# Attention loop of `attend`: value products moved one key tile later, with a fourth probabilities buffer

A Trainium2 kernel in raw Bass, reviewed for correctness before it was run.

## The reference

~~~python
import numpy as np
import jax
import jax.numpy as jnp
def _softmax(x, axis=-1):
    return jax.nn.softmax(x, axis=axis)
def _gelu(x):
    return jax.nn.gelu(x, approximate=True)
def _silu(x):
    return jax.nn.silu(x)
def _sigmoid(x):
    return jax.nn.sigmoid(x)
def _layernorm(x, axis=-1, eps=1e-05):
    m = jnp.mean(x, axis=axis, keepdims=True)
    v = jnp.var(x, axis=axis, keepdims=True)
    return (x - m) / jnp.sqrt(v + eps)
def _scatter_add(tgt, idx, src, axis=0):
    return tgt.at[idx].add(src)
def _segment_sum(src, seg, n):
    return jax.ops.segment_sum(src, seg, n)
kernel_name = 'mk_xattn_ffn_d2_seqx_r4_227c76'
def setup_inputs(seed: int=0):
    np.random.seed(seed)
    _w = jnp.asarray
    def _rec_inputs():
        import jax
        import jax.numpy as jnp
        _rk = jax.random.key(seed)
        x = -0.0002928 + 1 * jax.random.normal(jax.random.fold_in(_rk, 1), (1, 2048, 256), jnp.float32)
        _lenS = 2048 - jax.random.randint(jax.random.fold_in(_rk, 7), (1,), 0, max(1, 2048 // 4) + 1, jnp.int32)
        _lenS2 = 1601 - jax.random.randint(jax.random.fold_in(_rk, 8), (1,), 0, max(1, 1601 // 4) + 1, jnp.int32)
        _ctx_1024P = jax.random.normal(jax.random.fold_in(_rk, 11), (1, 16, 256), jnp.float32)
        _ctx_1024c = jax.random.dirichlet(jax.random.fold_in(_rk, 511), 0.3 * jnp.ones((16,), jnp.float32), (1, 1601))
        _ctx_1024t = jnp.einsum('bsk,bkd->bsd', _ctx_1024c, _ctx_1024P)
        _ctx_1024t = _ctx_1024t * jax.lax.rsqrt(jnp.mean(jnp.square(_ctx_1024t)) + 1e-12) * 0.953939
        ctx_1024 = -1.39393e-06 + 0.999914 * (_ctx_1024t + 0.3 * jax.random.normal(jax.random.fold_in(_rk, 611), (1, 1601, 256), jnp.float32))
        _validS = jnp.arange(2048)[None, :] < _lenS[:, None]
        _validS2 = jnp.arange(1601)[None, :] < _lenS2[:, None]
        _causal = jnp.tril(jnp.ones((2048, 2048), dtype=bool))
        mask_BxS2_ik0 = jnp.where(jnp.broadcast_to(_validS2[:, :], (1, 1601)), 0, 1).astype(jnp.int32)
        return (x, ctx_1024, mask_BxS2_ik0)
    x, ctx_1024, mask_BxS2_ik0 = _rec_inputs()
    def _L0_xattn_setup():
        import jax, jax.numpy as jnp
        import numpy as np
        B, SQ, SKV, D, H = (2, 512, 512, 256, 16)
        W = D // H
        def _heads(x):
            b, s, _ = x.shape
            return x.reshape(b, s, H, W).transpose(0, 2, 1, 3)
        key = jax.random.key(seed)
        ks = jax.random.split(key, 10)
        s = 1.0 / np.sqrt(D)
        return {'x_q': jax.random.normal(ks[0], (B, SQ, D), jnp.float32), 'x_k': jax.random.normal(ks[1], (B, SKV, D), jnp.float32), 'x_v': jax.random.normal(ks[2], (B, SKV, D), jnp.float32), 'mask': jax.random.randint(ks[3], (B, SKV), 0, 2, jnp.int32), 'Wq': jax.random.normal(ks[4], (D, D), jnp.float32) * s, 'bq': jnp.zeros((D,), jnp.float32), 'Wk': jax.random.normal(ks[5], (D, D), jnp.float32) * s, 'bk': jnp.zeros((D,), jnp.float32), 'Wv': jax.random.normal(ks[6], (D, D), jnp.float32) * s, 'bv': jnp.zeros((D,), jnp.float32)}
    _L0_xattn_all = _L0_xattn_setup()
    _L0_xattn_in = {k: v for k, v in _L0_xattn_all.items() if k in ('Wq', 'bq', 'Wk', 'bk', 'Wv', 'bv')}
    del _L0_xattn_all
    def _L0_ffn_setup():
        import math
        import jax, jax.numpy as jnp
        import numpy as np
        B, T, D, H, E, K, S = (4, 1024, 256, 512, 16, 2, 2)
        ROUTE_SCALE = 1.0
        def _swiglu(x, w1, w3, w2):
            return jax.nn.silu(x @ w1) * (x @ w3) @ w2
        key = jax.random.key(seed)
        ks = jax.random.split(key, 9)
        s = 0.02
        return {'x': jax.random.normal(ks[0], (B, T, D), jnp.float32), 'gate_w': jax.random.normal(ks[1], (D, E), jnp.float32) * s, 'gate_b': jnp.zeros((E,), jnp.float32), 'ew1': jax.random.normal(ks[2], (E, D, H), jnp.float32) * s, 'ew3': jax.random.normal(ks[3], (E, D, H), jnp.float32) * s, 'ew2': jax.random.normal(ks[4], (E, H, D), jnp.float32) * s, 'sw1': jax.random.normal(ks[5], (S, D, H), jnp.float32) * s, 'sw3': jax.random.normal(ks[6], (S, D, H), jnp.float32) * s, 'sw2': jax.random.normal(ks[7], (S, H, D), jnp.float32) * s}
    _L0_ffn_all = _L0_ffn_setup()
    _L0_ffn_in = {k: v for k, v in _L0_ffn_all.items() if k in ('gate_w', 'gate_b', 'ew1', 'ew3', 'ew2', 'sw1', 'sw3', 'sw2')}
    del _L0_ffn_all
    def _L1_xattn_setup():
        import jax, jax.numpy as jnp
        import numpy as np
        DIM = 256
        SCALE_DIM = 4
        QK_DIM = DIM // SCALE_DIM
        B, S = (4, 1024)
        key = jax.random.key(seed)
        ks = jax.random.split(key, 8)
        std = 1.0 / np.sqrt(DIM)
        return {'q': jax.random.normal(ks[0], (B, S, DIM), jnp.float32), 'k': jax.random.normal(ks[1], (B, S, DIM), jnp.float32), 'v': jax.random.normal(ks[2], (B, S, DIM), jnp.float32), 'Wq': jax.random.normal(ks[3], (QK_DIM, DIM), jnp.float32) * std, 'bq': jnp.zeros((QK_DIM,), jnp.float32), 'Wk': jax.random.normal(ks[4], (QK_DIM, DIM), jnp.float32) * std, 'bk': jnp.zeros((QK_DIM,), jnp.float32), 'Wv': jax.random.normal(ks[5], (DIM, DIM), jnp.float32) * std, 'bv': jnp.zeros((DIM,), jnp.float32)}
    _L1_xattn_all = _L1_xattn_setup()
    _L1_xattn_in = {k: v for k, v in _L1_xattn_all.items() if k in ('Wq', 'bq', 'Wk', 'bk', 'Wv', 'bv')}
    del _L1_xattn_all
    def _L1_ffn_setup():
        import jax, jax.numpy as jnp
        import numpy as np
        EPS = 1e-05
        def rmsnorm(x):
            var = jnp.mean(jnp.square(x), axis=-1, keepdims=True)
            return x * jax.lax.rsqrt(var + 1e-06)
        def activation_quant(x):
            scale = 127.0 / jnp.clip(jnp.max(jnp.abs(x), axis=-1, keepdims=True), EPS, None)
            return jnp.clip(jnp.round(x * scale), -128, 127) / scale
        def weight_quant(w):
            scale = 1.0 / jnp.clip(jnp.mean(jnp.abs(w)), EPS, None)
            return jnp.clip(jnp.round(w * scale), -1, 1) / scale
        def bitlinear(x, w, b):
            xn = rmsnorm(x)
            xq = xn + jax.lax.stop_gradient(activation_quant(xn) - xn)
            wq = w + jax.lax.stop_gradient(weight_quant(w) - w)
            return jnp.einsum('bsi,oi->bso', xq, wq) + b
        key = jax.random.key(seed)
        k1, k2, k3 = jax.random.split(key, 3)
        B, S, D, H = (4, 512, 256, 1024)
        x = jax.random.normal(k1, (B, S, D), dtype=jnp.float32)
        w1 = jax.random.normal(k2, (H, D), dtype=jnp.float32) * D ** (-0.5)
        b1 = jnp.zeros((H,), dtype=jnp.float32)
        w2 = jax.random.normal(k3, (D, H), dtype=jnp.float32) * H ** (-0.5)
        b2 = jnp.zeros((D,), dtype=jnp.float32)
        return {'x': x, 'w1': w1, 'b1': b1, 'w2': w2, 'b2': b2}
    _L1_ffn_all = _L1_ffn_setup()
    _L1_ffn_in = {k: v for k, v in _L1_ffn_all.items() if k in ('w1', 'b1', 'w2', 'b2')}
    del _L1_ffn_all
    return {'x': x, 'ctx_1024': ctx_1024, 'mask_BxS2_ik0': mask_BxS2_ik0, 'L0_xattn_Wq': _L0_xattn_in['Wq'], 'L0_xattn_bq': _L0_xattn_in['bq'], 'L0_xattn_Wk': _L0_xattn_in['Wk'], 'L0_xattn_bk': _L0_xattn_in['bk'], 'L0_xattn_Wv': _L0_xattn_in['Wv'], 'L0_xattn_bv': _L0_xattn_in['bv'], 'L0_ffn_gate_w': _L0_ffn_in['gate_w'], 'L0_ffn_gate_b': _L0_ffn_in['gate_b'], 'L0_ffn_ew1': _L0_ffn_in['ew1'], 'L0_ffn_ew3': _L0_ffn_in['ew3'], 'L0_ffn_ew2': _L0_ffn_in['ew2'], 'L0_ffn_sw1': _L0_ffn_in['sw1'], 'L0_ffn_sw3': _L0_ffn_in['sw3'], 'L0_ffn_sw2': _L0_ffn_in['sw2'], 'L1_xattn_Wq': _L1_xattn_in['Wq'], 'L1_xattn_bq': _L1_xattn_in['bq'], 'L1_xattn_Wk': _L1_xattn_in['Wk'], 'L1_xattn_bk': _L1_xattn_in['bk'], 'L1_xattn_Wv': _L1_xattn_in['Wv'], 'L1_xattn_bv': _L1_xattn_in['bv'], 'L1_ffn_w1': _L1_ffn_in['w1'], 'L1_ffn_b1': _L1_ffn_in['b1'], 'L1_ffn_w2': _L1_ffn_in['w2'], 'L1_ffn_b2': _L1_ffn_in['b2']}
def reference(x, ctx_1024, mask_BxS2_ik0, L0_xattn_Wq, L0_xattn_bq, L0_xattn_Wk, L0_xattn_bk, L0_xattn_Wv, L0_xattn_bv, L0_ffn_gate_w, L0_ffn_gate_b, L0_ffn_ew1, L0_ffn_ew3, L0_ffn_ew2, L0_ffn_sw1, L0_ffn_sw3, L0_ffn_sw2, L1_xattn_Wq, L1_xattn_bq, L1_xattn_Wk, L1_xattn_bk, L1_xattn_Wv, L1_xattn_bv, L1_ffn_w1, L1_ffn_b1, L1_ffn_w2, L1_ffn_b2):
    import jax
    import jax.numpy as jnp
    def _L0_xattn_ref(x_q, x_k, x_v, mask, Wq, bq, Wk, bk, Wv, bv):
        import jax, jax.numpy as jnp
        import numpy as np
        B, SQ, SKV, D, H = (2, 512, 512, 256, 16)
        W = D // H
        def _heads(x):
            b, s, _ = x.shape
            return x.reshape(b, s, H, W).transpose(0, 2, 1, 3)
        q = _heads(x_q @ Wq.T + bq)
        k = _heads(x_k @ Wk.T + bk)
        v = _heads(x_v @ Wv.T + bv)
        scores = jnp.einsum('bhqw,bhkw->bhqk', q, k) / np.sqrt(W).astype(np.float32)
        m = mask[:, None, None, :].astype(scores.dtype)
        scores = scores - 10000.0 * (1.0 - m)
        p = jax.nn.softmax(scores, axis=-1)
        h = jnp.einsum('bhqk,bhkw->bhqw', p, v)
        return h.transpose(0, 2, 1, 3).reshape(x_q.shape[0], x_q.shape[1], D)
    def _L0_ffn_ref(x, gate_w, gate_b, ew1, ew3, ew2, sw1, sw3, sw2):
        import math
        import jax, jax.numpy as jnp
        import numpy as np
        B, T, D, H, E, K, S = (4, 1024, 256, 512, 16, 2, 2)
        ROUTE_SCALE = 1.0
        def _swiglu(x, w1, w3, w2):
            return jax.nn.silu(x @ w1) * (x @ w3) @ w2
        Bx, Tx, Dx = x.shape
        flat = x.reshape(-1, Dx)
        N = flat.shape[0]
        n_experts = gate_w.shape[1]
        logits = flat @ gate_w
        scores = jax.nn.softmax(logits.astype(jnp.float32), -1) + gate_b
        _, topi = jax.lax.top_k(scores, K)
        weights = jnp.take_along_axis(logits, topi, axis=-1) * ROUTE_SCALE
        weights = weights.astype(flat.dtype)
        capacity = math.ceil(N * K / n_experts * 1.25)
        def per_expert(gid, w1, w3, w2):
            match = topi == gid
            assigned = match.any(-1)
            w_tok = jnp.sum(jnp.where(match, weights, 0.0), -1)
            wm = jnp.where(assigned, w_tok, -jnp.inf)
            vals, idx = jax.lax.top_k(wm, capacity)
            valid = assigned[idx]
            xs = flat[idx]
            y = _swiglu(xs, w1, w3, w2) * jnp.where(valid, vals, 0.0)[:, None]
            return (idx, y)
        idxs, ys = jax.vmap(per_expert)(jnp.arange(n_experts), ew1, ew3, ew2)
        out = jnp.zeros_like(flat).at[idxs.reshape(-1)].add(ys.reshape(-1, Dx))
        shared = jax.vmap(lambda w1, w3, w2: _swiglu(flat, w1, w3, w2))(sw1, sw3, sw2)
        out = out + shared.mean(0)
        return out.reshape(Bx, Tx, Dx)
    def _L1_xattn_ref(q, k, v, Wq, bq, Wk, bk, Wv, bv):
        import jax, jax.numpy as jnp
        import numpy as np
        DIM = 256
        SCALE_DIM = 4
        QK_DIM = DIM // SCALE_DIM
        B, S = (4, 1024)
        scale = jnp.asarray(np.sqrt(QK_DIM), q.dtype)
        qp = jnp.einsum('bsd,ed->bse', q, Wq) + bq
        kp = jnp.einsum('bsd,ed->bse', k, Wk) + bk
        vp = jnp.einsum('bsd,ed->bse', v, Wv) + bv
        z = jnp.einsum('bqe,bke->bqk', qp, kp)
        z = jax.nn.sigmoid(z / scale)
        return jnp.einsum('bqk,bkd->bqd', z, vp)
    def _L1_ffn_ref(x, w1, b1, w2, b2):
        import jax, jax.numpy as jnp
        import numpy as np
        EPS = 1e-05
        def rmsnorm(x):
            var = jnp.mean(jnp.square(x), axis=-1, keepdims=True)
            return x * jax.lax.rsqrt(var + 1e-06)
        def activation_quant(x):
            scale = 127.0 / jnp.clip(jnp.max(jnp.abs(x), axis=-1, keepdims=True), EPS, None)
            return jnp.clip(jnp.round(x * scale), -128, 127) / scale
        def weight_quant(w):
            scale = 1.0 / jnp.clip(jnp.mean(jnp.abs(w)), EPS, None)
            return jnp.clip(jnp.round(w * scale), -1, 1) / scale
        def bitlinear(x, w, b):
            xn = rmsnorm(x)
            xq = xn + jax.lax.stop_gradient(activation_quant(xn) - xn)
            wq = w + jax.lax.stop_gradient(weight_quant(w) - w)
            return jnp.einsum('bsi,oi->bso', xq, wq) + b
        h = bitlinear(x, w1, b1)
        h = jax.nn.gelu(h, approximate=False)
        return bitlinear(h, w2, b2)
    x = x + _L0_xattn_ref(_layernorm(x, axis=-1), ctx_1024, ctx_1024, mask_BxS2_ik0, L0_xattn_Wq, L0_xattn_bq, L0_xattn_Wk, L0_xattn_bk, L0_xattn_Wv, L0_xattn_bv)
    x = x + _L0_ffn_ref(_layernorm(x, axis=-1), L0_ffn_gate_w, L0_ffn_gate_b, L0_ffn_ew1, L0_ffn_ew3, L0_ffn_ew2, L0_ffn_sw1, L0_ffn_sw3, L0_ffn_sw2)
    x = x + _L1_xattn_ref(_layernorm(x, axis=-1), ctx_1024, ctx_1024, L1_xattn_Wq, L1_xattn_bq, L1_xattn_Wk, L1_xattn_bk, L1_xattn_Wv, L1_xattn_bv)
    x = x + _L1_ffn_ref(_layernorm(x, axis=-1), L1_ffn_w1, L1_ffn_b1, L1_ffn_w2, L1_ffn_b2)
    return x
_drawn_inputs = setup_inputs
def setup_inputs(seed=0):
    import zlib
    import numpy as np
    out = dict(_drawn_inputs(seed))
    spreads = {'L0_xattn_bq': (0.0, 0.8),
     'L0_xattn_bk': (0.0, 2.0),
     'L0_xattn_bv': (0.0, 0.1),
     'L0_ffn_gate_b': (0.0, 0.8),
     'L1_xattn_bq': (0.0, 0.352),
     'L1_xattn_bk': (0.0, 0.1),
     'L1_xattn_bv': (0.0, 0.1),
     'L1_ffn_b1': (0.0, 2.0),
     'L1_ffn_b2': (0.0, 2.0)}
    factors = {'L0_ffn_gate_w': 8.0,
     'L0_ffn_ew1': 8.0,
     'L0_ffn_ew3': 8.0,
     'L0_ffn_ew2': 8.0,
     'L0_ffn_sw1': 8.0,
     'L0_ffn_sw3': 8.0,
     'L0_ffn_sw2': 8.0,
     'L1_ffn_w1': 44.347,
     'L1_ffn_w2': 38.409}
    for name, (base, spread) in spreads.items():
        noise = np.random.default_rng([zlib.crc32(name.encode()), seed]).standard_normal(out[name].shape)
        drawn = base * np.exp(spread * noise) if base else spread * noise
        out[name] = jnp.asarray(drawn.astype(out[name].dtype))
    for name, factor in factors.items():
        out[name] = (out[name] * factor).astype(out[name].dtype)
    return out
~~~

## The kernel before

This version passed the check below.

Parts that the change does not touch are left out, as marked.

~~~python
from contextlib import ExitStack
import concourse.bass as bass
from concourse import mybir
F32 = mybir.dt.float32
BF16 = mybir.dt.bfloat16
I32 = mybir.dt.int32
U32 = mybir.dt.uint32
ALU = mybir.AluOpType
ACT = mybir.ActivationFunctionType
AX = mybir.AxisListType
P = 128
BANK = 512
N = 2048
D = 256
DC = D // P
NT = N // P
S = 1601
KT = -(-S // P)
TAIL = S - (KT - 1) * P
EPS_LN = 1e-5
H = 16
W = D // H
GROUPS = 4
HG = H // GROUPS
QB = N // BANK
STEPS = GROUPS * QB
QT = BANK // P
HEAD_PE = 32
THIRDS_K = (0, 1, 0, 2, 0, 1)
THIRDS_Q = (0, 0, 1, 0, 2, 1)
ROWS_PROD = W * len(THIRDS_K)
ROWS_MASKED = ROWS_PROD + 2
ROWS_ALL = ROWS_MASKED + 3
Q_LOAD = 16 * len(THIRDS_Q)
MASK_RAW = 10000.0 * W ** 0.5
SCORE_SCALE = W ** -0.5
WHOLE = S // BANK
REST = S - WHOLE * BANK
RING = 4
CHUNKS_QT = HG * WHOLE + 1
CHUNKS = QT * CHUNKS_QT
BANKS = 3
PLACES = KT * HG
LEAD = 24
def key_rows(t):
    return P if t < KT - 1 else TAIL
def sub(flat, start, count):
    return flat[:, bass.ds(start, count)]
class Memory:
    def __init__(self, nc, scope):
        self.nc, self.scope = nc, scope
    def sb(self, name, shape, dt=F32):
        return self.scope.enter_context(self.nc.sbuf_tensor(name, shape, dt))
    def ps(self, name, shape, dt=F32):
        return self.scope.enter_context(self.nc.psum_tensor(name, shape, dt))
    def sem(self, name):
        return self.scope.enter_context(self.nc.semaphore(name))
def make_identity(pool, ident, zeroed, made):
    pool.memset(ident[:, :], 0.0).then_inc(zeroed, 1)
    pool.wait_ge(zeroed, 1)
    pool.affine_select(out=ident[:, :], in_=ident[:, :], compare_op=ALU.not_equal, fill=1.0, base=0,
                       pattern=[[-1, P]], channel_multiplier=1).then_inc(made, 1)
def load_step_queries(sp, q_aug, q_parts_dram, count, done):
    for r, i in enumerate(THIRDS_Q):
        sp.dma_start(
            q_aug[W * r:W * (r + 1), bass.ds(count % RING * (HG * BANK), HG * BANK)].rearrange("p (h n) -> p h n", h=HG),
            q_parts_dram[i, bass.ds(count // QB * (HG * W), HG * W), bass.ds(count % QB * BANK, BANK)
                         ].rearrange("(h w) n -> w h n", h=HG)
        ).then_inc(done, 16)
def project(nc, a, keep, x_tok, q_parts_dram, k_parts_dram):
    with ExitStack() as scope:
        m = Memory(nc, scope)
        ctxT = m.sb("ctxT", [P, DC, S])
        wq, wk, wv = (m.sb(f"w{c}_0", [P, DC, D]) for c in "qkv")
        bq, bk = m.sb("bq_col", [P, DC]), m.sb("bk_col", [P, DC])
        bv = m.sb("bv_rows", [P, D])
        mask_i = m.sb("mask_int", [1, S], I32)
        mask_raw = mask_i[:, :].bitcast(F32)
        mask_hi = m.sb("mask_hi", [1, S], BF16)
        mask_lo = m.sb("mask_lo", [1, S], BF16)
        normed = m.sb("normed", [P, NT, D])
        norm = Norm(m, "ln1", normed)
        normedT = m.sb("normedT", [P, DC, N])
# ... lines 84 to 95 left out
        FILLS_T = DC * (NT // 4)
        PIECES = [(which, mm, n0, min(width, n0 + BANK)) for which, width in (("k", S), ("q", N))
                  for mm in range(DC) for n0 in range(0, width, BANK)]
        PIECES_K = sum(piece[0] == "k" for piece in PIECES)
        FIRST_K = PIECES_K // DC
# ... lines 101 to 103 left out
        def _(sp):
# ... lines 105 to 121 left out
            for j, (which, mm, n0, n1) in enumerate(PIECES):
                sp.wait_ge(split, j + 1)
                dram = k_parts_dram if which == "k" else q_parts_dram
                sp.dma_start(dram[:, mm * P:(mm + 1) * P, n0:n1].rearrange("i p n -> p i n"), thirds[j % 4][:, :, 0:n1 - n0]
                             ).then_inc(thirds_out[j % 4], 16)
# ... lines 127 to 158 left out
        def _(pe):
            fills = 0
            def take_bank():
                if fills >= 4:
                    seen = fills - 3
                    if seen <= n_act:
                        pe.wait_ge(bank_free_act, seen)
                    else:
                        pe.wait_ge(bank_free_act, n_act)
                        pe.wait_ge(bank_free_dve, seen - n_act)
                return bank[fills % 4]
            pe.wait_ge(ident_made, 1)
            for g in range(NT // 4):
# ... lines 172 to 179 left out
            for j, (which, mm, n0, n1) in enumerate(PIECES):
                src, w = (normedT, wq) if which == "q" else (ctxT, wk)
                if j == 0:
                    pe.wait_ge(ctx_in, 16)
# ... lines 184 to 202 left out
        def _(act):
# ... lines 204 to 214 left out
            for j, (which, mm, n0, n1) in enumerate(PIECES):
                bias = bq if which == "q" else bk
                act.wait_ge(bank_full, fills + 1)
                if j >= 2:
# ... lines 219 to 222 left out
                               bias=bias[:, mm:mm + 1])
                act.activation(thirds[j % 4][:, 0, 0:n1 - n0], bank[fills % 4][:, 0:n1 - n0], ACT.Identity,
                               bias=bias[:, mm:mm + 1]).then_inc(bank_free_act, 1)
                fills += 1
        @block.vector
        def _(dve):
            norm.on_vector(dve, x_tok, lambda g: dve.wait_ge(x_in[g], 16))
            dve.wait_ge(mask_in, 16)
            dve.tensor_scalar(mask_raw, mask_i[:, :], MASK_RAW, -MASK_RAW, ALU.mult, ALU.add).then_inc(mask_split, 1)
            dve.wait_ge(mask_split, 1)
            dve.tensor_copy(mask_hi[:, :], mask_raw).then_inc(mask_split, 1)
            dve.wait_ge(mask_split, 2)
            dve.tensor_tensor(mask_lo[:, :], mask_raw, mask_hi[:, :], ALU.subtract).then_inc(mask_split, 1)
            for j, (_, _, n0, n1) in enumerate(PIECES):
                whole = full[j % 2][:, 0:n1 - n0]
                t0, t1, t2 = (thirds[j % 4][:, i, 0:n1 - n0] for i in range(3))
                dve.wait_ge(bank_free_act, FILLS_T + j + 1)
                dve.tensor_tensor(whole, whole, t0, ALU.subtract).then_inc(steps, 1)
                dve.wait_ge(steps, 2 * j + 1)
                dve.tensor_copy(t1, whole).then_inc(steps, 1)
                dve.wait_ge(steps, 2 * j + 2)
                dve.tensor_tensor(t2, whole, t1, ALU.subtract).then_inc(split, 1)
            dve.wait_ge(bv_in, 16)
            dve.wait_ge(values_set, 1)
            for t in range(KT):
                rows = key_rows(t)
                f = n_act + t
                dve.wait_ge(bank_full, f + 1)
                dve.tensor_tensor(keep["values"][0:rows, :, t, :, 0:W],
                                  bank[f % 4][0:rows, 0:D].rearrange("p (g h w) -> p g h w", g=GROUPS, h=HG),
                                  bv[0:rows, :].rearrange("p (g h w) -> p g h w", g=GROUPS, h=HG),
                                  ALU.add).then_inc(bank_free_dve, 1)
def attend(nc, keep, x_tok, q_parts_dram):
    with ExitStack() as scope:
        m = Memory(nc, scope)
        q_aug = keep["q_aug_flat"]
        k_flat = keep["k_aug"][:, :, :].rearrange("p h n -> p (h n)")
        values = keep["values_flat"]
        ident, ident_bf = keep["ident"], keep["ident_bf"]
        vals = m.sb("group_values", [P, KT, HG, HEAD_PE])
        probs = [m.sb(f"probs{i}", [P, HG, BANK]) for i in range(3)]
        acc_sb = m.sb("acc_sb", [P, BANK])
        max_part = m.sb("max_part", [P, QT, HG, WHOLE + 1])
        max_raw = m.sb("max_raw", [P, QT, HG])
        max_rest = m.sb("max_rest", [P, QT, HG])
        max_thirds = m.sb("max_thirds", [P, QT, 3, HG], BF16)
        max_rows = m.sb("max_rows", [3 * HG, BANK], BF16)
        recip = m.sb("recip", [P, QT, HG])
        head_out = m.sb("head_out", [P, QT, HG, W])
        scores = [m.ps(f"scores{i}", [P, 2, BANK]) for i in range(2)]
        ring = [m.ps(f"ring{i}", [P, BANK]) for i in range(BANKS)]
        acc = m.ps("acc", [P, BANK])
        score_free = m.sem("score_free")
        q_in = keep["q_in"]
        score_ready = m.sem("score_ready")
        probs_free = m.sem("probs_free")
        ring_free = m.sem("ring_free")
        ring_ready = m.sem("ring_ready")
        acc_free = m.sem("acc_free")
        thirds_ready = m.sem("thirds_ready")
        added = m.sem("added")
        max_placed = m.sem("max_placed")
        vals_ready = m.sem("vals_ready")
        max_chain = m.sem("max_chain")
        out_chain = m.sem("out_chain")
        CHAIN_MAX = 4
        HALF = KT // 2 + 1
        SUMS_AT = 2 * HG + 2
        ROWS_LATER = 6
        def is_first(it):
            return isinstance(it, int) and it == 0
        def is_last(it):
            return isinstance(it, int) and it == STEPS - 1
        def entries_of(it, ahead):
            taken = 0 if is_first(it) else LEAD
            plan = [(1, c) for c in range(taken, CHUNKS)] if ahead >= 1 else []
            complete = len(plan)
            plan += [(2, c) for c in range(LEAD)] if ahead >= 2 else []
            if ahead >= 1:
                plan.insert(min(complete + ROWS_LATER, len(plan)), "rows")
            if not is_first(it):
                plan.insert(min(SUMS_AT, len(plan)), "sums")
            return plan
        BEFORE_FIRST = CHUNKS + 1
        IN_FIRST = len(entries_of(0, 2))
        IN_STEP = CHUNKS + 2
        assert IN_STEP % BANKS == 0
        def entries_before(it):
            if is_first(it):
                return BEFORE_FIRST
            if is_last(it):
                return entries_before(STEPS - 2) + len(entries_of(STEPS - 2, 1))
            return IN_STEP * it + BEFORE_FIRST + IN_FIRST - IN_STEP
        def bank_of(it, n):
            return ring[(entries_before(it if isinstance(it, int) else 1) + n) % BANKS]
        def sums_turned(it):
            return 1 if is_last(it) else SUMS_AT + 1
        ENTRIES = entries_before(STEPS - 1) + len(entries_of(STEPS - 1, 0)) + 1
        def chunk_products(c):
            qt, part = divmod(c, CHUNKS_QT)
            if part < CHUNKS_QT - 1:
                return [(qt, part // WHOLE, part % WHOLE * BANK, BANK, 0)]
            return [(qt, h, WHOLE * BANK, REST, h * REST) for h in range(HG)]
        block = scope.enter_context(nc.Block())
        @block.tensor
        def _(pe):
            pe.sem_inc(probs_free, 3)
            pe.sem_inc(score_ready, 1)
            def max_chunk(bank, it, c):
                for qt, h, k0, n, at in chunk_products(c):
                    last = pe.matmul(bank[:, at:at + n],
                                     q_aug[0:ROWS_MASKED, bass.ds(it % RING * (HG * BANK) + h * BANK + qt * P, P)],
                                     k_flat[0:ROWS_MASKED, bass.ds(it // QB * (HG * S) + h * S + k0, n)],
                                     start=True, stop=True)
                last.then_inc(ring_ready, 1)
            def turn_rows(bank, count):
                pe.wait_ge(thirds_ready, count + 1)
                rows = bank[:, :].bitcast(BF16)
                for qt in range(QT):
                    last = pe.transpose(rows[0:3 * HG, qt * P:(qt + 1) * P],
                                        max_thirds[:, qt, :, :].rearrange("p a b -> p (a b)"), ident_bf[:, :])
                last.then_inc(ring_ready, 1)
            def turn_sums(bank, count):
                pe.wait_ge(acc_free, count + 2)
                for qt in range(QT):
                    last = pe.transpose(bank[:, qt * P:(qt + 1) * P], acc_sb[:, qt * P:(qt + 1) * P], ident[:, :])
                last.then_inc(ring_ready, 1)
            def score(it, t, h):
                pair, j = divmod(h, 2)
                rows = key_rows(t % KT)
                if j == 0:
                    pe.wait_ge(score_free, 2 * KT * it + 2 * t + pair + 1)
                at = it + t // KT
                last = pe.matmul(scores[pair][0:rows, j, :],
                                 k_flat[0:ROWS_ALL, bass.ds(at // QB * (HG * S) + h * S + t % KT * P, rows)],
                                 q_aug[0:ROWS_ALL, bass.ds(at % RING * (HG * BANK) + h * BANK, BANK)],
                                 start=True, stop=True)
                if j == 1:
                    last.then_inc(score_ready, 1)
            def weigh(it, t):
                rows = key_rows(t)
                pe.wait_ge(score_free, 2 * KT * it + 2 * t + 4)
                if t == 0:
                    pe.wait_ge(vals_ready, 2 * it + 1)
                    pe.wait_ge(acc_free, it + 1)
                if t == HALF:
                    pe.wait_ge(vals_ready, 2 * it + 2)
                slot = 2 if t == KT - 1 else t % 2
                for h in range(HG):
                    last = pe.matmul(acc[HEAD_PE * h:HEAD_PE * (h + 1), :], vals[0:rows, t, h, :],
                                     probs[slot][0:rows, h, :], start=(t == 0), stop=(t == KT - 1),
                                     tile_position=(0, HEAD_PE * h))
                last.then_inc(probs_free, 1)
            def fill(it, entry, n):
                pe.wait_ge(ring_free, entries_before(it) + n + 1)
                bank = bank_of(it, n)
                if entry == "sums":
                    turn_sums(bank, it - 1)
                elif entry == "rows":
                    turn_rows(bank, it + 1)
                else:
                    ahead, c = entry
                    if entry == (2, 0):
                        pe.wait_ge(q_in, Q_LOAD * (it + 3))
                    max_chunk(bank, it + ahead, c)
            def step(it, ahead):
                entries = entries_of(it, ahead)
                rate = max(len(entries), IN_STEP)
                done = 0
                for t in range(KT):
                    if t == KT - 1 and ahead >= 1:
                        pe.wait_ge(max_placed, 16 * it + 32)
                    for h in range(HG):
                        if t < KT - 1 or ahead >= 1:
                            score(it, t + 1, h)
                        due = min(len(entries), -(-(HG * t + h + 1) * rate // PLACES))
                        for n in range(done, due):
                            fill(it, entries[n], n)
                        done = due
                        if h == (1 if ahead == 2 else HG - 1):
                            weigh(it, t)
            pe.wait_ge(q_in, Q_LOAD)
            for c in range(CHUNKS):
                pe.wait_ge(ring_free, c + 1)
                max_chunk(ring[c % BANKS], 0, c)
            pe.wait_ge(q_in, 2 * Q_LOAD)
            pe.wait_ge(ring_free, CHUNKS + 1)
            turn_rows(ring[CHUNKS % BANKS], 0)
            pe.wait_ge(max_placed, 16)
            for h in range(HG):
                score(0, 0, h)
            pe.wait_ge(keep["rest_in"], 16 * len(THIRDS_K) * (GROUPS - 1))
            step(0, 2)
            with pe.Fori(1, STEPS - 2) as it:
                step(it, 2)
            step(STEPS - 2, 1)
            step(STEPS - 1, 0)
            pe.wait_ge(ring_free, ENTRIES)
            turn_sums(ring[(ENTRIES - 1) % BANKS], STEPS - 1)
        @block.scalar
        def _(act):
            act.sem_inc(score_free, 2)
            act.sem_inc(acc_free, 1)
            def copy_sums(count):
                act.wait_ge(probs_free, KT * count + KT + 3)
                if not is_first(count):
                    act.wait_ge(ring_ready, entries_before(count) + sums_turned(count))
                act.activation(acc_sb[:, :], acc[:, :], ACT.Copy).then_inc(acc_free, 1)
            def step(it, ahead):
                for t in range(KT):
                    rows = key_rows(t)
                    slot = 2 if t == KT - 1 else t % 2
                    back = {0: 1, 1: 2, KT - 1: 3}.get(t, t + 2)
                    act.wait_ge(probs_free, KT * it + back)
                    for pair in range(2):
                        act.wait_ge(score_ready, 2 * KT * it + 2 * t + pair + 2)
                        act.activation(probs[slot][0:rows, 2 * pair:2 * pair + 2, :], scores[pair][0:rows, :, :],
                                       ACT.Exp, scale=SCORE_SCALE).then_inc(score_free, 1)
                    if t == 0 and not is_first(it):
                        copy_sums(it - 1)
            step(0, 2)
            with act.Fori(1, STEPS - 2) as it:
                step(it, 2)
            step(STEPS - 2, 1)
            step(STEPS - 1, 0)
            copy_sums(STEPS - 1)
        @block.gpsimd
        def _(pool):
            def place_values(count, half):
                lo, hi = (0, HALF) if half == 0 else (HALF, KT)
                if not is_first(count):
                    pool.wait_ge(probs_free, KT * (count - 1) + hi + 3)
                pool.tensor_copy(vals[:, lo:hi, :, :].rearrange("p t h w -> p (t h w)"),
                                 values[:, bass.ds(count // QB * (KT * HG * HEAD_PE) + lo * (HG * HEAD_PE),
                                                   (hi - lo) * HG * HEAD_PE)]).then_inc(vals_ready, 1)
            place_values(0, 0)
            place_values(0, 1)
            with pool.Fori(1, STEPS) as it:
                place_values(it, 0)
                place_values(it, 1)
        @block.vector
        def _(dve):
            dve.sem_inc(ring_free, BANKS)
            def reduce_chunk(bank, c):
                qt, part = divmod(c, CHUNKS_QT)
                if part < CHUNKS_QT - 1:
                    h, k = divmod(part, WHOLE)
                    dve.tensor_reduce(max_part[:, qt, h, k:k + 1], bank[:, :], AX.X, ALU.max).then_inc(ring_free, 1)
                else:
                    dve.tensor_reduce(max_part[:, qt, :, WHOLE],
                                      bank[:, 0:HG * REST].rearrange("p (h n) -> p h n", h=HG), AX.X, ALU.max
                                      ).then_inc(ring_free, 1)
            def copy_rows(bank, count):
                if not is_first(count):
                    dve.wait_ge(max_placed, 16 * count)
                dve.tensor_copy(max_rows[:, :], bank[:, :].bitcast(BF16)[0:3 * HG, 0:BANK]).then_inc(ring_free, 1)
            th = [max_thirds[:, :, i, :] for i in range(3)]
            raw, rest = max_raw[:, :, :], max_rest[:, :, :]
            def split_maxima(count, reduced, part):
                if part == 0:
                    dve.wait_ge(ring_free, reduced + BANKS)
                    dve.tensor_reduce(raw, max_part[:, :, :, :], AX.X, ALU.max).then_inc(max_chain, 1)
                    dve.wait_ge(max_chain, CHAIN_MAX * count + 1)
                    return
                if part == 1:
                    dve.tensor_scalar(th[0], raw, -1.0, None, ALU.mult).then_inc(max_chain, 1)
                    return
                dve.wait_ge(max_chain, CHAIN_MAX * count + part)
                if part == 2:
# ... lines 492 to 508 left out
            def step(it, ahead):
                entries = entries_of(it, ahead)
                base = entries_before(it)
                split_from = max([n for n, e in enumerate(entries) if isinstance(e, tuple) and e[0] == 1], default=None)
                for n, entry in enumerate(entries):
                    dve.wait_ge(ring_ready, base + n + 1)
                    bank = bank_of(it, n)
                    if entry == "sums":
                        divide_sums(bank, it - 1)
                    elif entry == "rows":
                        copy_rows(bank, it + 1)
                    else:
                        reduce_chunk(bank, entry[1])
                    if n > 0 and entries[n - 1] == "sums" or entry == "sums" and n == len(entries) - 1:
                        add_sums(it - 1, base + (n if entry != "sums" else n + 1))
                    if ahead >= 1 and n >= split_from:
                        parts = [n - split_from] if ahead == 2 else range(5) if n == split_from else []
                        for part in parts:
                            if part < 5:
# ... lines 528 to 535 left out
            step(0, 2)
            with dve.Fori(1, STEPS - 2) as it:
                step(it, 2)
            step(STEPS - 2, 1)
            step(STEPS - 1, 0)
            dve.wait_ge(ring_ready, ENTRIES)
            divide_sums(ring[(ENTRIES - 1) % BANKS], STEPS - 1)
            add_sums(STEPS - 1, ENTRIES)
        @block.sync
        def _(sp):
# ... lines 546 to 548 left out
            def place(count):
                at = entries_of(count - 1, 1 if is_last(count) else 2).index("rows") if not is_first(count) else 0
                sp.wait_ge(ring_free, (entries_before(count - 1) + at if not is_first(count) else CHUNKS) + 1 + BANKS)
                sp.dma_start(
                    q_aug[ROWS_MASKED:ROWS_ALL, bass.ds(count % RING * (HG * BANK), HG * BANK)],
# ... lines 554 to 558 left out
            place(1)
            with sp.Fori(1, STEPS - RING + 1) as it:
                sp.wait_ge(score_ready, 2 * KT * it + 1)
                load_queries(it + RING - 1)
                place(it + 1)
            for count in range(STEPS - RING + 2, STEPS):
                place(count)
            sp.wait_ge(max_placed, 16 * STEPS)
E = 16
F = 512
FC = F // P
GATE_PE = P // (N // BANK)
SHARED = 2
TOP = 2
CAP = -(-N * TOP * 5 // (E * 4))
CAP_TILES = -(-CAP // P)
SLOTS = E * CAP
CHUNK_TOK = N // (P // E)
NCH = N // CHUNK_TOK
KEY_BITS = 16
KEY_ABOVE = 131072.0
C_SUM, C_BEFORE = 0, P
C_BASE = 2 * P
C_EXPERT = C_BASE + 1
C_DUMMY = C_EXPERT + E
C_ALL = C_DUMMY + TOP * NT
def shape_constants(np):
# ... lines 586 to 593 left out
    for k in range(TOP):
        c[:, C_DUMMY + k * NT:C_DUMMY + (k + 1) * NT] = SLOTS + k * N + t
    return c
NORM_GROUP = 4
NORM_GROUPS = NT // NORM_GROUP
class Norm:
# ... lines 600 to 616 left out
    def _stats_of(self, g):
        return 1 + 2 * NORM_GROUP * (g + 1)
    def normalize(self, dve, x_tok, g):
        part = slice(NORM_GROUP * g, NORM_GROUP * (g + 1))
# ... lines 621 to 639 left out
def route_and_share(nc, a, keep, x_tok, normed, slots_in_dram, route):
    with ExitStack() as scope:
# ... lines 642 to 684 left out
        UB = SHARED * FC
        BLOCKS = N // BANK
        KEYS_AT = 6
        EVENTS = []
        for blk_ in range(BLOCKS):
            for u_ in range(UB):
                EVENTS.append(("up", UB * blk_ + u_))
                if u_ == 1 and blk_ > 0:
                    EVENTS.append(("down", blk_ - 1))
        EVENTS.append(("down", BLOCKS - 1))
        SEARCH_FROM = ("up", KEYS_AT + 1)
        ROUNDS = 2 * KEY_BITS
        def rounds_of(event):
            first = 0
            for e in EVENTS[EVENTS.index(SEARCH_FROM):]:
                if e == event:
                    return first
                first += 2 if e[0] == "up" else 2 * (BANK // P)
            return -ROUNDS
        SEARCH_END = next(e for e in EVENTS if rounds_of(e) >= 0 and
                          rounds_of(e) + (2 if e[0] == "up" else 2 * (BANK // P)) >= ROUNDS)
        OFFS_AT = SEARCH_END
        TURN_AT = EVENTS[EVENTS.index(SEARCH_END) + 2]
# ... lines 708 to 739 left out
        def _(pe):
# ... lines 741 to 789 left out
            for event in EVENTS:
                kind, n = event
                (unit if kind == "up" else down)(n, rounds_of(event))
                if event == ("up", 0):
                    pe.wait_ge(gated_copied, 1)
# ... lines 795 to 815 left out
        def _(act):
            norm.on_scalar(act, 0)
            for f in range(DC * NT // 4):
                g, c = divmod(f, DC)
                if c == 0 and g + 1 < NORM_GROUPS:
                    norm.on_scalar(act, g + 1)
                act.wait_ge(t_full, f + 1)
# ... lines 823 to 834 left out
        def _(dve):
# ... lines 836 to 841 left out
            def over_experts(x):
                return x[:, :].rearrange("p (t o) -> p t o", o=1).broadcast_to([P, NT, E])
            def over_tokens(x):
                return x.rearrange("p (o e) -> p o e", o=1).broadcast_to([P, NT, E])
            def unit(n):
                dve.wait_ge(silu_done, n + 1)
# ... lines 848 to 887 left out
            def lay_keys():
                for s in range(2):
# ... lines 890 to 892 left out
                    if s == 0:
                        link(dve.tensor_copy(lo_tok[:, s], v))
                    else:
                        dve.tensor_copy(lo_tok[:, s], v).then_inc(keys_ready, 1)
            def take_keys():
# ... lines 898 to 906 left out
            def end_round(n):
                if not 0 <= n < ROUNDS:
                    return
                step = 2.0 ** (KEY_BITS - 1 - n % KEY_BITS)
                dve.wait_ge(summed, n + 1)
# ... lines 912 to 915 left out
                if n == ROUNDS - 1:
                    rank()
                else:
                    count_keys(n + 1)
            def lower_keys():
# ... lines 921 to 968 left out
            for event in EVENTS:
                kind, n = event
                if ungated is not None:
                    unit(ungated)
                    ungated = None
# ... lines 974 to 984 left out
                if kind == "up":
                    for j in range(2):
                        end_round(first_round + j)
                    ungated = n
                else:
                    for tt in range(BANK // P):
                        for j in range(2):
# ... lines 992 to 999 left out
def run_experts(nc, a, keep, slots_in_dram, slots_out_dram):
    with ExitStack() as scope:
# ... lines 1002 to 1020 left out
        TAIL_CAP = CAP - (CAP_TILES - 1) * P
# ... lines 1022 to 1024 left out
        def expert_slots(dram, e, t):
            return dram[bass.ds(e * CAP + t * P, sizes[t]), :]
        @block.sync
        def _(sp):
# ... lines 1029 to 1055 left out
        def _(pe):
            def turn_rows(e, i, r):
                pe.wait_ge(rows_in[i], 16 * CAP_TILES * (r + 1))
                if not isinstance(e, int) or e > 0:
                    pe.wait_ge(rowsT_ready, DC * e)
                for c in range(DC):
# ... lines 1062 to 1137 left out
QK = 64
ZQ = 256
ZB = N // ZQ
ZT = ZQ // P
HID = 1024
HC = HID // P
RMS_EPS, QUANT_EPS = 1e-6, 1e-5
ROUND = 12582912.0
LEVELS = 127.0
class Quantization:
    def __init__(self, m):
        self.norm = Norm(m, "ln4", m.sb("ln4_normed", [P, NT, D]))
        self.squares = m.sb("normed_squares", [P, NORM_GROUP * D])
        self.eps = m.sb("rms_eps", [P, 1])
        self.ssq, self.big, self.root, self.factor, self.back = (
            m.sb(f"quant_{n}", [P, NT]) for n in ("ssq", "big", "root", "factor", "back"))
        self.eps_set, self.big_done = m.sem("rms_eps_set"), m.sem("big_done")
        self.squared, self.rooted = m.sem("normed_squared"), m.sem("normed_rooted")
# ... lines 1156 to 1183 left out
    def hold(self, dve, w_mean, g):
        dve.wait_ge(self.rooted, g + 1)
        dve.wait_ge(self.big_done, g + 1)
        part = slice(NORM_GROUP * g, NORM_GROUP * (g + 1))
        scales(dve, lambda ins: self.link(dve, ins), self.root[:, part], self.big[:, part], self.back[:, part],
               self.factor[:, part], w_mean[:, 0:1])
        for t in range(NORM_GROUP * g, NORM_GROUP * (g + 1)):
# ... lines 1191 to 1195 left out
        dve.tensor_scalar(tiles, tiles, ROUND + LEVELS, ROUND - LEVELS - 1, ALU.min, ALU.max).then_inc(self.held, 1)
def scales(dve, link, root, big, back, factor, w_mean):
    link(dve.reciprocal(root, root))
    link(dve.tensor_tensor(back, big, root, ALU.mult))
    link(dve.tensor_scalar(back, back, QUANT_EPS, 1.0 / LEVELS, ALU.max, ALU.mult))
    link(dve.reciprocal(factor, back))
    link(dve.tensor_tensor(factor, factor, root, ALU.mult))
    link(dve.tensor_scalar(back, back, w_mean, None, ALU.mult))
def combine_and_attend(nc, a, keep, x_tok, slots_out_dram, route, ternary, quant):
    with ExitStack() as scope:
# ... lines 1206 to 1231 left out
        Z_AHEAD = len(z_bank) - 1
        def z_bank_of(i, t):
            n = KT * i + t
            return z_bank[n if n <= Z_AHEAD else (n - Z_AHEAD - 1) % Z_AHEAD]
        assert (2 * KT - Z_AHEAD - 1) % Z_AHEAD == 0
        FILLS_K = -(-S // BANK)
        FILLS_V = KT
        FILLS_T = DC * NT // 4
        FILLS_Q = N // BANK
# ... lines 1241 to 1264 left out
        def _(pe):
            fills = 0
            def take_bank():
                if fills >= 4:
                    seen = fills - 3
                    pe.wait_ge(by_act, min(seen, FILLS_K) + max(0, seen - FILLS_K - FILLS_V))
                    if seen > FILLS_K:
                        pe.wait_ge(by_dve, min(seen - FILLS_K, FILLS_V))
                return bank[fills % 4]
            pe.wait_ge(kin, 48)
            for n0 in range(0, S, BANK):
# ... lines 1276 to 1310 left out
            def score(b, i, t):
                rows = key_rows(t)
                pe.wait_ge(z_done, KT * b + t + 1)
                pe.matmul(z_bank_of(i, t)[0:rows, 0:ZQ], kT[:, t * P:t * P + rows], qT[:, bass.ds(b * ZQ, ZQ)],
                          start=True, stop=True).then_inc(z_ready, 1)
            def weigh(b, i, k):
                tt, t = divmod(k, KT)
                rows = key_rows(t)
# ... lines 1319 to 1326 left out
            def block_step(b, i):
                for t in range(KT):
                    score(b, i, t)
                    for j in range(ZT):
                        weigh(b - 1, 1 - i, ZT * t + j)
            for t in range(KT):
                score(0, 0, t)
# ... lines 1334 to 1337 left out
            for k in range(ZT * KT):
                weigh(ZB - 1, 1, k)
        @block.scalar
        def _(act):
# ... lines 1342 to 1381 left out
        def _(dve):
# ... lines 1383 to 1426 left out
            for g in range(NORM_GROUPS):
                for b in range(blocks * g, blocks * (g + 1)):
                    add_out(b)
                    if g and b == blocks * g:
                        quant.hold(dve, ternary["w_mean"], g - 1)
                dve.wait_ge(o_done, ZT * blocks * (g + 1) + 2)
                quant.stats_and_norm(dve, x_tok, g)
            quant.hold(dve, ternary["w_mean"], NORM_GROUPS - 1)
def feed_forward(nc, a, keep, x_tok, ternary, quant, out):
    with ExitStack() as scope:
# ... lines 1437 to 1446 left out
        q2T = [m.sb(f"q2T_{i}", [P, HC, P], BF16) for i in range(2)]
        ssq, big, root, factor, back = (m.sb(f"hidden_{n}", [P, NT]) for n in ("ssq", "big", "root", "factor", "back"))
        pre = [m.ps(f"pre{i}", [P, 2, BANK]) for i in range(2)]
        turn = [m.ps(f"fturn{i}", [P, 2 * BANK], BF16) for i in range(2)]
# ... lines 1451 to 1464 left out
        GT = 4
# ... lines 1466 to 1483 left out
        def _(pe):
# ... lines 1485 to 1504 left out
            def turn_hidden(t, i):
                pe.wait_ge(q2_ready, t + 1)
                if not isinstance(t, int) or t >= 2:
                    pe.wait_ge(q2T_ready, t - 1)
                for c in range(HC):
# ... lines 1510 to 1567 left out
        def _(dve):
# ... lines 1569 to 1580 left out
            def bias(t, i):
                dve.wait_ge(pre_ready, t + 1)
                dve.scalar_tensor_tensor(h[:, bass.ds(t, 1), :].rearrange("p o (a n) -> p (o a) n", a=2), pre[i][:, :, :],
                                         quant.back[:, bass.ds(t, 1)], b1[:, :].rearrange("p (a n) -> p a n", a=2),
                                         ALU.mult, ALU.add).then_inc(pre_read, 1)
            def largest(t):
# ... lines 1587 to 1598 left out
            dve.wait_ge(h_seen, NT)
            scales(dve, link, root[:, :], big[:, :], back[:, :], factor[:, :], w_mean[:, 1:2])
            def quantize(t, i):
                if not isinstance(t, int) or t >= 2:
                    dve.wait_ge(q2_ready, t - 1)
                hv = h[:, bass.ds(t, 1), :].rearrange("p o d -> p (o d)")
# ... lines 1605 to 1608 left out
            def finish(t, i):
                dve.wait_ge(y_ready, t + 1)
                xv = x_tok[:, bass.ds(t, 1), :].rearrange("p o d -> p (o d)")
                dve.scalar_tensor_tensor(xv, y_bank[i][:, 0:D], back[:, bass.ds(t, 1)], xv, ALU.mult, ALU.add
                                         ).then_inc(y_done, 1)
            dve.wait_ge(b2_added, NT)
# ... lines 1615 to 1622 left out
def build(nc, a, out):
    q_parts_dram = nc.dram_tensor("q_parts", (3, D, N), BF16, kind="Internal").ap()
    k_parts_dram = nc.dram_tensor("k_parts", (3, D, S), BF16, kind="Internal").ap()
    with ExitStack() as scope:
# ... lines 1627 to 1643 left out
        slots_in = nc.dram_tensor("slots_in", (SLOTS + TOP * N, D), F32, kind="Internal").ap()
        slots_out = nc.dram_tensor("slots_out", (SLOTS, D), F32, kind="Internal").ap()
# ... lines 1646 to 1662 left out
def kernel(**inputs):
# ... lines 1664 to 1700 left out
    for name, a in laid.items():
        a = _np.ascontiguousarray(a)
        arrays[f"in_{name}"] = a
        aps[name] = nc.dram_tensor(f"in_{name}", a.shape, _mybir.dt.from_np(a.dtype), kind="ExternalInput").ap()
    out = nc.dram_tensor("out_x", (1, N, D), F32, kind="ExternalOutput").ap()
    build(nc, aps, out)
    r = _run(nc, [arrays], core_ids=[0])
    return r.results[0]["out_x"]
~~~

## The change

The change lets the TensorE run each tile's value product one key tile after that tile's exponentials, so the product no longer waits on ScalarE work that has just been issued. The last tile of a step is weighed at the start of the next step, and a closing `weigh(STEPS - 1, KT - 1)` drains the pipeline. Three rotating probabilities buffers plus one kept for the last tile hold the extra tile in flight. The ScalarE waits on `probs_free` and the place of `copy_sums` are shifted to match.

~~~diff
--- before.py
+++ after.py
@@ -39,8 +39,9 @@
 RING = 4
 CHUNKS_QT = HG * WHOLE + 1
 CHUNKS = QT * CHUNKS_QT
 BANKS = 3
+SLOT_LAST = 3
 PLACES = KT * HG
 LEAD = 24
 def key_rows(t):
     return P if t < KT - 1 else TAIL
@@ -259,9 +260,9 @@
         k_flat = keep["k_aug"][:, :, :].rearrange("p h n -> p (h n)")
         values = keep["values_flat"]
         ident, ident_bf = keep["ident"], keep["ident_bf"]
         vals = m.sb("group_values", [P, KT, HG, HEAD_PE])
-        probs = [m.sb(f"probs{i}", [P, HG, BANK]) for i in range(3)]
+        probs = [m.sb(f"probs{i}", [P, HG, BANK]) for i in range(SLOT_LAST + 1)]
         acc_sb = m.sb("acc_sb", [P, BANK])
         max_part = m.sb("max_part", [P, QT, HG, WHOLE + 1])
         max_raw = m.sb("max_raw", [P, QT, HG])
         max_rest = m.sb("max_rest", [P, QT, HG])
@@ -317,8 +318,10 @@
             return ring[(entries_before(it if isinstance(it, int) else 1) + n) % BANKS]
         def sums_turned(it):
             return 1 if is_last(it) else SUMS_AT + 1
         ENTRIES = entries_before(STEPS - 1) + len(entries_of(STEPS - 1, 0)) + 1
+        def slot_of(t):
+            return SLOT_LAST if t == KT - 1 else t % SLOT_LAST
         def chunk_products(c):
             qt, part = divmod(c, CHUNKS_QT)
             if part < CHUNKS_QT - 1:
                 return [(qt, part // WHOLE, part % WHOLE * BANK, BANK, 0)]
@@ -366,9 +369,9 @@
                     pe.wait_ge(vals_ready, 2 * it + 1)
                     pe.wait_ge(acc_free, it + 1)
                 if t == HALF:
                     pe.wait_ge(vals_ready, 2 * it + 2)
-                slot = 2 if t == KT - 1 else t % 2
+                slot = slot_of(t)
                 for h in range(HG):
                     last = pe.matmul(acc[HEAD_PE * h:HEAD_PE * (h + 1), :], vals[0:rows, t, h, :],
                                      probs[slot][0:rows, h, :], start=(t == 0), stop=(t == KT - 1),
                                      tile_position=(0, HEAD_PE * h))
@@ -399,9 +402,12 @@
                         for n in range(done, due):
                             fill(it, entries[n], n)
                         done = due
                         if h == (1 if ahead == 2 else HG - 1):
-                            weigh(it, t)
+                            if t > 0:
+                                weigh(it, t - 1)
+                            elif not is_first(it):
+                                weigh(it - 1, KT - 1)
             pe.wait_ge(q_in, Q_LOAD)
             for c in range(CHUNKS):
                 pe.wait_ge(ring_free, c + 1)
                 max_chunk(ring[c % BANKS], 0, c)
@@ -416,8 +422,9 @@
             with pe.Fori(1, STEPS - 2) as it:
                 step(it, 2)
             step(STEPS - 2, 1)
             step(STEPS - 1, 0)
+            weigh(STEPS - 1, KT - 1)
             pe.wait_ge(ring_free, ENTRIES)
             turn_sums(ring[(ENTRIES - 1) % BANKS], STEPS - 1)
         @block.scalar
         def _(act):
@@ -430,17 +437,17 @@
                 act.activation(acc_sb[:, :], acc[:, :], ACT.Copy).then_inc(acc_free, 1)
             def step(it, ahead):
                 for t in range(KT):
                     rows = key_rows(t)
-                    slot = 2 if t == KT - 1 else t % 2
-                    back = {0: 1, 1: 2, KT - 1: 3}.get(t, t + 2)
+                    slot = slot_of(t)
+                    back = {0: 1, 1: 1, 2: 2, KT - 1: 3}.get(t, t + 1)
                     act.wait_ge(probs_free, KT * it + back)
                     for pair in range(2):
+                        if (t, pair) == (1, 1) and not is_first(it):
+                            copy_sums(it - 1)
                         act.wait_ge(score_ready, 2 * KT * it + 2 * t + pair + 2)
                         act.activation(probs[slot][0:rows, 2 * pair:2 * pair + 2, :], scores[pair][0:rows, :, :],
                                        ACT.Exp, scale=SCORE_SCALE).then_inc(score_free, 1)
-                    if t == 0 and not is_first(it):
-                        copy_sums(it - 1)
             step(0, 2)
             with act.Fori(1, STEPS - 2) as it:
                 step(it, 2)
             step(STEPS - 2, 1)
~~~

## The check

The check is the build for the chip, then a run in the instruction-level simulator with its race detector on. The run must end, and the outputs must be finite and agree with the reference within bounds. The ways it can end:

A. it passes
B. a data race: two accesses to the same memory (SBUF, PSUM or DRAM) that nothing orders, a PSUM bank conflict among them
C. a semaphore race: a wait that different increments can meet, or an increment or clear that is not ordered with a wait and can change what the wait sees
D. deadlock or hang: instructions wait on each other for ever, whether the build finds the cycle, the simulator stops, or the run times out
E. NaN or inf turns up in an output or on the way
F. wrong values: finite, but they differ from the reference by more than the check allows
G. a read of memory that was never written or still holds another tile's data, or an access out of bounds
H. the build refuses the kernel: no space, an operand or instruction that the hardware rules do not allow, or a check of the builder such as low-precision accumulation
I. the chip stops the program with an error

## The review, before the run

Sizes: KT = 13, STEPS = 16, HG = 4, PLACES = 52, IN_STEP = 54, SUMS_AT = 10, HALF = 7.

**Probabilities slots: safe.** `probs_free` starts at 3, so it reads 13·it + t + 4 once `weigh(it, t)` is done.
- For t = 3..11 the slot's earlier reader is `weigh(it, t-3)`, which gives 13·it + t + 1. That equals the default `t + 1`.
- t = 1 and t = 2 reuse the slots of the previous step's tiles 10 and 11, giving 1 and 2. Tile 12 reuses its own slot, giving 3. All match `back`.
- t = 0 needs only 0 and waits for 1, which is stricter and harmless.
- `weigh` waits for `2 * KT * it + 2 * t + 4`. With two initial credits, that means both pairs of tile t are written.

**`acc`: ordered.** `copy_sums(c)` waits for 13c + 16, which is `weigh(c, 12)`. The next `weigh(it, 0)` waits for `acc_free` at it + 1, so the read of `acc` precedes the `start=True` write.

**`acc_sb`: ordered.** `copy_sums(c)` waits on `ring_ready` for the transpose of the previous sums before it overwrites the buffer.

**`vals`: ordered.** Pool's second half waits for `KT * (count - 1) + hi + 3`, which is `weigh(count-1, 12)`. That now comes in place 0 of step `count`, well before `weigh(count, 7)` needs it.

**Space.** One more buffer costs 8 KiB per partition, making `attend` about 45 KiB of its own. The visible buffers of `project` (`ctxT`, `normed`, `normedT`, weights, mask rows) come to more beside the same `keep`. PSUM is unchanged at 4 + 3 + 1 banks.

**Score chain: no cycle.** `score(it, t+1, 0)` at place t waits for the exponential of tile t. That needs `weigh(it, t-3)`, issued at place t-2.

**Order of `turn_sums` against the moved `weigh`.** `turn_sums(bank, it-1)` begins with `pe.wait_ge(acc_free, count + 2)`. It therefore needs `copy_sums(it-1)`, and so `weigh(it-1, 12)`. That product is now issued by the same engine inside step `it`, at t = 0, so the fill must come after it.

- Steps 1 to 13: "sums" is entry 10. The due formula reaches 11 at 4t + h + 1 = 10, which is t = 2, h = 1. `weigh(it-1, 12)` is at t = 0, h = 1. Safe.
- Step 14 (`ahead` = 1): entry 10 is again at t = 2, h = 1, and the weigh is at t = 0, h = 3. Safe.
- Step 15 (`ahead` = 0): `entries_of(15, 0)` starts from an empty plan, and `plan.insert(min(SUMS_AT, len(plan)), "sums")` puts "sums" at index 0. At t = 0, h = 0, due = min(1, ceil(54/52)) = 1, so `fill(15, "sums", 0)` runs at once. It waits for `acc_free` ≥ 16.

`acc_free` starts at 1 and has received `copy_sums(0)` to `copy_sums(13)`, so it stands at 15. The sixteenth count is `copy_sums(14)`, which waits for `probs_free` ≥ 13·14 + 16 = 198. The credits and the weighs through `weigh(14, 11)` give 3 + 194 = 197.

The missing one is `weigh(14, 12)`. The line `if h == (1 if ahead == 2 else HG - 1):` puts it at t = 0, h = 3 of step 15, behind the blocked TensorE wait.

ScalarE cannot get round this. It stops even earlier, at tile 1 pair 0, because `score(15, 1, 1)` is also behind that wait, and `copy_sums(14)` comes after that exponential. VectorE waits for the ring entry. No other engine increments either semaphore.

In the old order, `weigh(14, 12)` ended step 14 and `copy_sums(14)` followed tile 0's exponentials, whose scores were already issued. Filling "sums" at the first place was legal then.

The place that deserves least trust is the head of `step(STEPS - 1, 0)`, where the fills run ahead of the carried-over `weigh`. No race or bad read was found in steps 0 to 14 that would be reported sooner.

A 2%, B 2%, C 1%, D 92%, E 0.5%, F 1%, G 0.5%, H 1%, I 0%.

Forecast: D.

## The result

The version deadlocked.

~~~text
DeadlockException: Deadlock detected!
simulate(): machine quiescent with 47 timeline(s) still parked — deadlock:
  core 0 I-2454: parked on DeviceAcquire { device: Engine { engine: PE, component: WAIT_STAGE }, role: OTHER, parts: DeviceParts { mask: 65535, mode: 0 } }
  core 0 I-2454: parked on SemWait { wait: SyncWait { sync_type: semaphore, id: 137, ant_name: Some("acc_free"), wait_mode: sem_ge_imm, wait_value: Some(16), wait_reg: None }, receive_overhead_ns: 29 }
  core 0 I-2455: parked on DeviceAcquire { device: Engine { engine: PE, component: WAIT_STAGE }, role: OTHER, parts: DeviceParts { mask: 65535, mode: 0 } }
  core 0 I-2456: parked on DeviceAcquire { device: Engine { engine: PE, component: WAIT_STAGE }, role: OTHER, parts: DeviceParts { mask: 65535, mode: 0 } }
  core 0 I-2457: parked on DeviceAcquire { device: Engine { engine: PE, component: WAIT_STAGE }, role: OTHER, parts: DeviceParts { mask: 65535, mode: 0 } }
  core 0 I-2458: parked on DeviceAcquire { device: Engine { engine: PE, component: WAIT_STAGE }, role: OTHER, parts: DeviceParts { mask: 65535, mode: 0 } }
  core 0 I-2460: parked on DeviceAcquire { device: Engine { engine: PE, component: WAIT_STAGE }, role: OTHER, parts: DeviceParts { mask: 65535, mode: 0 } }
  core 0 I-2461: parked on DeviceAcquire { device: Engine { engine: PE, component: WAIT_STAGE }, role: OTHER, parts: DeviceParts { mask: 65535, mode: 0 } }
  core 0 I-2463: parked on DeviceAcquire { device: Engine { engine: PE, component: WAIT_STAGE }, role: OTHER, parts: DeviceParts { mask: 65535, mode: 0 } }
  core 0 I-2471: parked on DeviceAcquire { device: Engine { engine: PE, component: ISSUE_QUEUE }, role: OTHER, parts: DeviceParts { mask: 65535, mode: 0 } }
  core 0 I-2916: parked on SemWait { wait: SyncWait { sync_type: semaphore, id: 133, ant_name: Some("score_ready"), wait_mode: sem_ge_imm, wait_value: Some(394), wait_reg: None }, receive_overhead_ns: 8 }
  core 0 I-2918: parked on DeviceAcquire { device: Engine { engine: Activation, component: WAIT_STAGE }, role: OTHER, parts: DeviceParts { 
~~~

## The repair

A later version passed the same check. Against the failing version:

~~~diff
--- before.py
+++ after.py
@@ -393,18 +393,20 @@
                 rate = max(len(entries), IN_STEP)
                 done = 0
                 for t in range(KT):
                     if t == KT - 1 and ahead >= 1:
                         pe.wait_ge(max_placed, 16 * it + 32)
                     for h in range(HG):
                         if t < KT - 1 or ahead >= 1:
                             score(it, t + 1, h)
                         due = min(len(entries), -(-(HG * t + h + 1) * rate // PLACES))
+                        if ahead == 0 and HG * t + h < SUMS_AT:
+                            due = 0
                         for n in range(done, due):
                             fill(it, entries[n], n)
                         done = due
                         if h == (1 if ahead == 2 else HG - 1):
                             if t > 0:
                                 weigh(it, t - 1)
                             elif not is_first(it):
                                 weigh(it - 1, KT - 1)
             pe.wait_ge(q_in, Q_LOAD)
~~~

## Why

**The lines.** The change moved the product of a step's last key tile into the next step, in `step` of the TensorE block:

- `if h == (1 if ahead == 2 else HG - 1):` followed by `elif not is_first(it):` and `weigh(it - 1, KT - 1)`

It left the fills where they were. In `fill`, the entry "sums" calls `turn_sums(bank, it - 1)`, which begins with `pe.wait_ge(acc_free, count + 2)`.

Count a place as HG·t + h, with HG = 4, KT = 13 and STEPS = 16. The last call is `step(STEPS - 1, 0)`, so `it` = 15 and `ahead` = 0. `entries_of(15, 0)` starts from an empty plan, and `plan.insert(min(SUMS_AT, len(plan)), "sums")` puts "sums" at index 0.

**TensorE order in step 15.**

1. Place 0: `score(15, 1, 0)`. Then `due` = min(1, ceil(54/52)) = 1, so `fill` runs "sums" and waits for `acc_free` ≥ 16.
2. Place 1: `score(15, 1, 1)`, which would signal `score_ready`.
3. Place 3: `weigh(14, 12)`.

**What the wait needs.** `acc_free` has 1 initial credit plus `copy_sums(0)` to `copy_sums(13)`, which makes 15. The sixteenth increment is `copy_sums(14)`. That is blocked in two ways, both by work behind the TensorE wait:

- On ScalarE it stands before the exponential of tile 1, pair 1, and so after that of tile 1, pair 0. Pair 0 waits for `score_ready` ≥ 2·13·15 + 2·1 + 0 + 2 = 394, which only `score(15, 1, 1)` completes.
- It then waits for `probs_free` ≥ 13·14 + 16 = 198. The credits and the products through `weigh(14, 11)` give 3 + 194 = 197, and `weigh(14, 12)` is the missing one.

**The tool's message.** It shows both ends: a PE wait on `acc_free` for 16 and a wait on `score_ready` for 394. `weigh(15, 0)` also waits for `acc_free` ≥ 16. However, it is issued at place 7, after `score(15, 1, 1)`, and ScalarE is still waiting for that score. So the parked wait belongs to `turn_sums`.

**Earlier steps.** In steps 1 to 14 "sums" is entry 10. It is filled at place 9, after the carried-over `weigh` at place 1 (place 3 in step 14) and after the scores of tile 1. Before the change, `weigh(14, 12)` closed step 14 and `copy_sums(14)` followed the exponentials of tile 0, whose scores had also been issued in step 14. A fill at place 0 was legal then.

**The repair.** Two lines do it:

- `if ahead == 0 and HG * t + h < SUMS_AT:`
- `due = 0`

They act only in the last step and hold "sums" back to place 10. By then `score(15, 1, 1)` (place 1) and `weigh(14, 12)` (place 3) have been issued, so both blocked paths open. `weigh(15, 0)` at place 7 has already required `acc_free` ≥ 16, so the `acc_free` wait in `turn_sums` is met when the fill arrives. This cures the order and hides nothing: no wait is weakened and no credit is added. The diff shown has no other changed line.

By counting, a threshold of place 4 would also do. Place 3 would not, because the fill comes before `weigh` within a place. Neither was run.

**Not settled.** Putting back only the old place of `copy_sums`, or only the old place of `weigh`, would each leave one of the two blocked paths by the same count; neither was run. The list of parked timelines is cut, so VectorE's own wait is not visible. The tool prints the values wanted, not the current ones.

## On a chip

A chip would hang too: the waits are ordinary semaphore waits in each engine's own program, and the missing increments stand behind the blocked TensorE wait. This rests on the code and on the Trainium skill, page "Debugging Trainium Hangs", which names unsatisfiable semaphore waits as a cause of kernel hangs; no chip run is shown.

## The review in hindsight

The review was right in letter and cause. The step that decided it was to take the moved `weigh` and replay the fill schedule separately for each kind of step: `ahead` of 2, of 1 and of 0. That turned up `plan.insert(min(SUMS_AT, len(plan)), "sums")` at index 0 for the empty plan, and so "At t = 0, h = 0, due = min(1, ceil(54/52)) = 1".

The numbers held. It predicted the wait for `acc_free` ≥ 16 and ScalarE's stop "at tile 1 pair 0", which is the `score_ready` value of 394 in the message.

It named the missing `weigh(14, 12)` first, and then the earlier stop at tile 1 pair 0, behind which the later place of `copy_sums` puts `copy_sums(14)`. By the count, the later place blocks on its own as well, so both moved parts needed the fill to come later.

A small flaw of wording: "place" means a key tile in "issued at place t-2" and "place 0 of step `count`", where the product is in the loop's first tile at h = 1 or h = 3, but HG·t + h in "at the first place".

## What to carry to other kernels

When work is carried over from the end of one step into the next, list every wait on the same engine that depends on that work, and check that each now comes after it in code order. Do this separately for the first, middle, next-to-last and last step. A schedule built with `min(..., len(plan))` can collapse to index 0 when the last step has nothing else to do. When the work on a second engine is moved at the same time, count its path to the awaited increment as well, since either path alone can close the cycle.
